# A change to a kernel

A Trainium2 kernel in raw Bass. Each change is traced through the code before it is run; then its result is given, and at the end why.

## The kernel

This version passes the check below. Parts that the changes do not touch are left out, as marked.

~~~python
from contextlib import ExitStack
import concourse.bass as bass
from concourse import mybir
ALU = mybir.AluOpType
ACT = mybir.ActivationFunctionType
F32 = mybir.dt.float32
F32R = mybir.dt.float32r
BF16 = mybir.dt.bfloat16
I32 = mybir.dt.int32
U32 = mybir.dt.uint32
U8 = mybir.dt.uint8
# ... lines 12 to 17 stand in the diff
    def __init__(self, eng, sem):
        self.eng, self.sem, self.base, self.k = eng, sem, 0, 0
    def on(self, eng):
        self.eng = eng
        return self
    def link(self, ins):
        self.k += 1
        ins.then_inc(self.sem, 1)
        self.eng.wait_ge(self.sem, self.base + self.k)
def adaln_block(nc, d, out):
    T, D = d["x"].shape
    B = d["cond"].shape[0]
    S = T // B
    C = d["cond"].shape[1]
    NT, KC, G = T // P, D // P, T // GT
    TG = GT // P
    NB = NT // B
    E1, _, M1 = d["W1"].shape
    MC = M1 // P
# ... lines 37 to 39 left out
    E2, _, H2 = d["w_gate"].shape
    HD = 16
    NH = D // HD
    HC = NH // KC
    VW = HD + 2
    LW = D + 2
    QT = S // P
    with ExitStack() as ctx:
        def sem(name):
            return ctx.enter_context(nc.semaphore(name))
        def sb(name, shape, dt=F32):
            return ctx.enter_context(nc.sbuf_tensor(name, shape, dt))
        ps = [ctx.enter_context(nc.psum_tensor(f"bank{i}", [P, GT], F32)) for i in range(8)]
        ident = sb("ident", [P, P])
        act_hi = sb("act_hi", [P, KC, T], F32R)
# ... lines 55 to 61 stand in the diff
        x_tok = d["x"].rearrange("(i p) d -> p i d", p=P)
        def transpose_stage(src):
            n0 = turns_done[0]
            turns_done[0] += KC * G
            with nc.Block() as block:
                @block.tensor
                def _(pe):
# ... lines 69 to 77 left out
                def _(act):
                    for u in range(KC * G):
                        k, g = u % KC, u // KC
                        act.wait_ge(turned, n0 + u + 1)
                        act.activation(act_hi[:, k, g * GT:(g + 1) * GT], ps[u % 4][:, :],
                                       ACT.Copy).then_inc(hi_done, 1)
                @block.vector
                def _(dve):
                    for u in range(KC * G):
                        k, g = u % KC, u // KC
                        sl = slice(g * GT, (g + 1) * GT)
                        dve.wait_ge(hi_done, n0 + u + 1)
                        dve.tensor_tensor(act_lo[:, k, sl], ps[u % 4][:, :], act_hi[:, k, sl],
                                          ALU.subtract).then_inc(lo_done, 1)
        def norm_rows(chain, act_req, act_ack, n_done, var_ap, tmp, eps, scale=1.0):
            chain.link(chain.eng.tensor_scalar(tmp, var_ap, scale, eps, ALU.mult, ALU.add))
            chain.eng.tensor_copy(tmp, tmp).then_inc(act_req, 1)
            chain.eng.wait_ge(act_ack, n_done)
            chain.link(chain.eng.reciprocal(tmp, tmp))
        def stage_gate1():
            loaded, tok_in, w_in = [sem(f"g1_xT{g}") for g in range(G)], sem("g1_x"), sem("g1_w")
# ... lines 99 to 104 stand in the diff
                    return st.enter_context(nc.sbuf_tensor(name, shape, dt))
                xT = sbl("g1_xTraw", [P, KC, T])
                xk = sbl("g1_xtok", [P, NT, D])
                junk = sbl("g1_junk", [P, D])
                wg = sbl("g1_wg", [P, KC, E1])
                rw = sbl("g1_rw", [P, KC])
                wgh, wgl = sbl("g1_wgh", [P, KC, E1], F32R), sbl("g1_wgl", [P, KC, E1], F32R)
                bia, bib = sbl("g1_ba", [P, E1]), sbl("g1_bb", [P, E1])
                gg = sbl("g1_gg", [C, E1])
                cT, cTb = sbl("g1_cT", [C, B]), sbl("g1_cTb", [C, B, P])
                ss, r = sbl("g1_ss", [P, NT]), sbl("g1_r", [P, NT])
# ... lines 116 to 123 stand in the diff
                    for g in range(G):
                        sp.dma_start(xT[:, :, g * GT:(g + 1) * GT],
                                     d["xT"].rearrange("(k p) t -> p k t", p=P)[:, :, g * GT:(g + 1) * GT]).then_inc(loaded[g], 16)
                    sp.dma_start(wg[:, :, :], d["wg_W"].rearrange("(k p) e -> p k e", p=P)).then_inc(w_in, 16)
                    sp.dma_start(rw[:, :], d["rms_w_cols"]).then_inc(w_in, 16)
                    sp.dma_start(bia[:, :], d["wg_b"].partition_broadcast(P)).then_inc(w_in, 16)
# ... lines 130 to 135 stand in the diff
                    pool.wait_ge(idn, 1)
                    pool.affine_select(out=ident[:, :], in_=ident[:, :], compare_op=ALU.not_equal, fill=1.0,
# ... lines 138 to 143 stand in the diff
                    act.wait_ge(tok_in, 16)
                    for i in range(NT):
                        if i:
                            act.wait_ge(sq, i)
                        act.activation(junk[:, :], xk[:, i, :], ACT.Square,
                                       accum_out=ss[:, i:i + 1]).then_inc(sq, 1)
                    act.wait_ge(root_in, 1)
# ... lines 151 to 154 left out
                def _(dve):
# ... lines 156 to 160 left out
                    dve.tensor_tensor(wgl[:, :, :], wg[:, :, :], wgh[:, :, :], ALU.subtract).then_inc(wready, 1)
                    dve.tensor_copy(cTb[:, :, :], cT[:, :].unsqueeze(2).to_broadcast([C, B, P])).then_inc(wready, 1)
# ... lines 163 to 181 left out
                    dve.tensor_tensor(z[:, :, :], z[:, :, :], mx[:, :].unsqueeze(2).to_broadcast([P, NT, E1]),
                                      ALU.subtract).then_inc(ein, 1)
                    dve.wait_ge(eout, 1)
                    ch.link(dve.tensor_reduce(sm[:, :], w8[:, :, :], AX.X, ALU.add))
                    ch.link(dve.reciprocal(sm[:, :], sm[:, :]))
                    ch.link(dve.tensor_tensor(w8[:, :, :], w8[:, :, :],
                                              sm[:, :].unsqueeze(2).to_broadcast([P, NT, E1]), ALU.mult))
                    for i in range(NT):
                        last = dve.max(top[:, i, :], w8[:, i, :])
                    ch.link(last)
                    for i in range(NT):
                        last = dve.max_index(idx[:, i, :], top[:, i, :], w8[:, i, :])
# ... lines 194 to 206 stand in the diff
                    for b in range(B):
                        last = pe.matmul(ps[1][:, b * E1:(b + 1) * E1], cTb[:, b, :], gg[:, :], start=True, stop=True)
                    last.then_inc(cbias, 1)
                    w2 = (wgh, wgl)
                    for i in range(NT):
                        if i % TG == 0:
                            pe.wait_ge(asplit, i // TG + 1)
                        for n, (k, (a, b)) in enumerate((k, p) for k in range(KC) for p in PASSES):
# ... lines 215 to 388 stand in the diff
                dve.tensor_tensor(lo, raw, hi, ALU.subtract).then_inc(done, 1)
        def stage_linear_attention():
            kvh = [ctx.enter_context(nc.sbuf_tensor(f"la_kv{h}", [P, B, KC, LW], F32R)) for h in "hl"]
            w_in, wsp = sem("la_win"), sem("la_wsplit")
            qps, qu, qm, qe = sem("la_qps"), sem("la_qu"), sem("la_qm"), sem("la_qe")
            kps, kt, ke, ks = sem("la_kps"), sem("la_kt"), sem("la_ke"), sem("la_ks")
            kvps, kvs, ones = sem("la_kvps"), sem("la_kvs"), sem("la_ones")
            with ExitStack() as st:
                def sbl(name, shape, dt=F32):
                    return st.enter_context(nc.sbuf_tensor(name, shape, dt))
# ... lines 399 to 407 left out
                def _(sp):
                    sp.dma_start(raw[:, :, :], d["Wqkv"].rearrange("(k p) n -> p k n", p=P)).then_inc(w_in, 16)
                    sp.dma_start(bq[:, :], d["bq_cols"]).then_inc(w_in, 16)
                    sp.dma_start(bkv[:, :], d["bqkv"][D:3 * D].partition_broadcast(P)).then_inc(w_in, 16)
                @block.tensor
                def _(pe):
# ... lines 414 to 430 left out
                    for i in range(NT):
# ... lines 432 to 434 left out
                        b0, first, fin = i // NB, i % NB == 0, i % NB == NB - 1
# ... lines 436 to 444 left out
                def _(act):
                    act.wait_ge(w_in, 48)
                    for n in range(NQ):
# ... lines 448 to 450 left out
                        act.activation(qu_sb[:, n % 2, :], ps[n % 2][:, :], ACT.Identity,
                                       bias=bq[:, n % KC:n % KC + 1]).then_inc(qu, 1)
# ... lines 453 to 466 left out
                def _(dve):
# ... lines 468 to 497 left out
                    for b in range(B):
                        dve.wait_ge(kvps, (b + 1) * NB)
                        for c in range(KC):
                            bank = ps[4 + 2 * (b % 2) + c][:, 0:LW]
# ... lines 502 to 504 left out
        def layer_norm(ch, dve, act_sems, src, stats, mv, rstd, gb, n_done, eps=1e-5):
# ... lines 506 to 520 left out
        def stage_linear_out(kvh):
            nps, nuse = sem("lo_ps"), sem("lo_used")
            req, ack, gin = sem("lo_req"), sem("lo_ack"), sem("lo_gin")
            with ExitStack() as st:
                def sbl(name, shape, dt=F32):
                    return st.enter_context(nc.sbuf_tensor(name, shape, dt))
# ... lines 527 to 531 left out
                def _(sp):
                    for n, name in enumerate(("g1", "be1")):
                        sp.dma_start(gb[:, n, :], d[name].partition_broadcast(P)).then_inc(gin, 16)
# ... lines 535 to 544 left out
                def _(act):
                    act.wait_ge(req, 1)
                    act.activation(rstd[:, :], rstd[:, :], ACT.Sqrt).then_inc(ack, 1)
# ... lines 548 to 559 left out
        def stage_feed_forward():
            w_in, wsp = sem("ff_win"), sem("ff_wsplit")
# ... lines 562 to 565 left out
            with ExitStack() as st:
                def sbl(name, shape, dt=F32):
                    return st.enter_context(nc.sbuf_tensor(name, shape, dt))
# ... lines 569 to 699 left out
                def _(sp):
                    for g in range(G):
                        sp.dma_start(xk[:, g * TG:(g + 1) * TG, :], x_tok[:, g * TG:(g + 1) * TG, :]).then_inc(xin[g], 16)
                @block.vector
                def _(dve):
                    for g in range(G):
                        sl = slice(g * TG, (g + 1) * TG)
                        dve.wait_ge(xin[g], 16)
                        dve.tensor_tensor(y[:, sl, :], y[:, sl, :], xk[:, sl, :], ALU.add).then_inc(radd, 1)
# ... lines 709 to 713 left out
                def sbl(name, shape, dt=F32):
                    return st.enter_context(nc.sbuf_tensor(name, shape, dt))
# ... lines 716 to 726 left out
                def _(sp):
                    for n, name in enumerate(("WqT", "WkT", "WvT")):
                        sp.dma_start(raw[:, n, :, :], d[name].rearrange("(k p) n -> p k n", p=P)).then_inc(w_in, 16)
                    sp.dma_start(m32[:, :, :], d["mask"].rearrange("(q p) t -> p q t", p=P)).then_inc(m_in, 16)
                @block.gpsimd
                def _(pool):
                    pool.memset(one[:, :], 1.0).then_inc(cset, 1)
                    pool.iota(rank[:, :], pattern=[[1, QT]], base=0, channel_multiplier=0,
                              allow_small_or_imprecise_dtypes=True).then_inc(cset, 1)
# ... lines 736 to 814 left out
        def stage_attention(kT, v_tok, n_live, live_at, mbias, pen, identb):
            names = ("dve", "built", "sps", "sub", "pex", "ptps", "ptev", "pvps", "pvuse", "alpha", "alex", "init", "used")
            dch, built, sps, sub, pex, ptps, ptev, pvps, pvuse, alpha, alex, init, used = (sem(f"at_{x}") for x in names)
            with ExitStack() as st:
                def sbl(name, shape, dt=F32):
                    return st.enter_context(nc.sbuf_tensor(name, shape, dt))
# ... lines 821 to 833 left out
                NSTEP = QT * KC
# ... lines 835 to 988 left out
                def sbl(name, shape, dt=F32):
                    return st.enter_context(nc.sbuf_tensor(name, shape, dt))
# ... lines 991 to 1000 left out
                def _(sp):
                    sp.dma_start(raw[:, :, :], d["WoT"].rearrange("(k p) n -> p k n", p=P)).then_inc(w_in, 16)
                    sp.dma_start(wc[:, :], d["WcT"]).then_inc(cin, 16)
                    sp.dma_start(cT[:, :], d["condT"]).then_inc(cin, 16)
                    sp.dma_start(bc[:, :], d["bc"].partition_broadcast(P)).then_inc(cin, 16)
                    sp.dma_start(rs[:, :], d["rms_scale"].partition_broadcast(P)).then_inc(cin, 16)
# ... lines 1007 to 1059 left out
                def sbl(name, shape, dt=F32):
                    return st.enter_context(nc.sbuf_tensor(name, shape, dt))
# ... lines 1062 to 1069 left out
                def _(sp):
                    sp.dma_start(gw[:, :], d["gate_w"]).then_inc(gin, 16)
# ... lines 1072 to 1129 left out
        def stage_experts2(comb):
            names = ("wsp", "dve", "hps", "sil", "h32", "hhi", "hsp", "ops", "used", "out")
            win = [sem(f"e2_win{n}") for n in range(2)]
            wsp, dch, hps, sil, h32d, hhi, hsp, ops, used, stored = (sem(f"e2_{x}") for x in names)
            LAG = 2
            NE = E2 + 1
            NW = 2 * KC * H2 + D
# ... lines 1137 to 1139 left out
            with ExitStack() as st:
                def sbl(name, shape, dt=F32):
                    return st.enter_context(nc.sbuf_tensor(name, shape, dt))
# ... lines 1143 to 1148 left out
                def _(sp):
                    def load(e, slot):
                        for name, o, c, n in (("w_gate", 0, KC, H2), ("w_up", OU, KC, H2), ("w_down", OD, 1, D)):
                            src = d[name].rearrange("e (c p) n -> p e c n", p=P)[:, bass.ds(e, 1), :, :]
                            sp.dma_start(raw[:, slot, o:o + c * n].rearrange("p (a c n) -> p a c n", a=1, c=c),
                                         src).then_inc(win[slot], 16)
# ... lines 1155 to 1170 left out
                def _(pe):
                    def up(s, step, e):
                        par, g = (s // G) % 2, s % G
# ... lines 1174 to 1182 left out
                    def down(s, step):
                        par = (s // G) % 2
# ... lines 1185 to 1212 left out
                def _(act):
                    act.nop().then_inc(sil, 2)
                    def body(s, step, *_):
                        if s is None:
                            return
                        act.wait_ge(hps, 2 * step + 1)
                        act.wait_ge(h32d, step + 1)
                        act.activation(sl_sb[:, s % 2, :], ps[s % 2][:, :], ACT.Silu).then_inc(sil, 1)
                    hidden_steps(act, body)
                @block.gpsimd
                def _(pool):
                    def body(s, step, *_):
                        if s is None:
                            return
                        pool.wait_ge(hhi, step + 1)
                        pool.tensor_tensor(hh[1][:, s % HS, :], h32[:, s % 2, :], hh[0][:, s % HS, :],
                                           ALU.subtract).then_inc(hsp, 1)
                    hidden_steps(pool, body)
                @block.vector
                def _(dve):
# ... lines 1233 to 1241 left out
                    def body(s, step, out_s, t, last_turn):
                        if s is not None:
                            dve.wait_ge(sil, step + 3)
                            dve.wait_ge(hps, 2 * step + 2)
                            if out_s is not None:
                                dve.wait_ge(hsp, step - 1)
                            dve.tensor_tensor(h32[:, s % 2, :], ps[2 + s % 2][:, :], sl_sb[:, s % 2, :],
                                              ALU.mult).then_inc(h32d, 1)
                            dve.wait_ge(h32d, step + 3)
                            dve.tensor_copy(hh[0][:, s % HS, :], h32[:, s % 2, :]).then_inc(hhi, 1)
                        if out_s is not None:
                            g = out_s % G
                            first = (step - LAG) * TG
                            for j in range(TG):
                                i = g * TG + j
                                dve.wait_ge(ops, first + j + 1)
                                dve.wait_ge(used, first + 1)
                                dve.scalar_tensor_tensor(out=y[:, i, :], in0=ps[4 + j][:, 0:D],
                                                         scalar=comb[:, i, bass.ds(2 * t + out_s // G, 1)],
                                                         in1=y[:, i, :], op0=ALU.mult, op1=ALU.add).then_inc(used, 1)
                            if g == G - 1 and s is not None:
                                par = out_s // G
                                if not (last_turn and par):
                                    chains[par].base, chains[par].k = t + 1, 0
                                    split(par, t + 2, chains[par])
# ... lines 1267 to 1272 stand in the diff
        stage_linear_out(kvh)
        transpose_stage(y)
        stage_feed_forward()
        stage_residual()
        transpose_stage(y)
        v_tok = sb("v_tok", [P, NT, D])
        with ExitStack() as st:
            def sbm(name, shape, dt=F32):
                return st.enter_context(nc.sbuf_tensor(name, shape, dt))
# ... lines 1282 to 1331 left out
~~~

## The check

Each version is built for the chip and then run in the instruction-level simulator with its race detector on. The run must end, and the outputs must be finite and agree with the reference within bounds. A version can fail by a data race, a semaphore race, a deadlock, NaN or inf, wrong values, a read of memory that it has not written, or a refusal by the build. The simulator fills memory that was never written with NaN and refuses most reads of bytes that still belong to an earlier tile.

## Change 1, to the kernel above

~~~diff
--- before.py
+++ after.py
@@ -12,6 +12,7 @@
 AX = mybir.AxisListType
 P = 128
 GT = 512
+ET = 256
 PASSES = ((0, 0), (0, 1), (1, 0))
 MASKED = -1e30
 class Chain:
@@ -55,7 +56,13 @@
         act_lo = sb("act_lo", [P, KC, T], F32R)
         actT = (act_hi, act_lo)
         y = sb("y", [P, NT, D])
-        cw = sb("cw", [P, NT, E1])
+        TILES = 2 * T // ET + 2 * (E1 - 2) + 2
+        LONG = (TILES + T // ET) * ET
+        x_rows = nc.dram_tensor("x_rows", [LONG, D], F32, kind="Internal").ap()
+        y_rows = nc.dram_tensor("y_rows", [LONG, D], F32, kind="Internal").ap()
+        top2 = sb("top2", [P, NT, 8])
+        place = sb("place", [P, NT, 2], U32)
+        tiles = sb("tiles", [P, 2, E1], I32)
         dve_chain = Chain(None, sem("dve_chain"))
         turned, hi_done, lo_done = sem("tr_turned"), sem("tr_hi"), sem("tr_lo")
         turns_done = [0]
@@ -99,6 +106,8 @@
             idn = sem("g1_ident")
             wready, asplit = sem("g1_wready"), sem("g1_split")
             sq, logit, cbias = sem("g1_sq"), sem("g1_logit"), sem("g1_cbias")
+            filled, selected, ranked, placed, scattered = (sem(f"g1_{x}") for x in (
+                "filled", "selected", "ranked", "placed", "scattered"))
             root_in, root, ein, eout = sem("g1_rootin"), sem("g1_root"), sem("g1_ein"), sem("g1_eout")
             with ExitStack() as st:
                 def sbl(name, shape, dt=F32):
@@ -116,8 +125,17 @@
                 bb = sbl("g1_bias", [P, B, E1])
                 z, w8 = sbl("g1_z", [P, NT, E1]), sbl("g1_w8", [P, NT, E1])
                 mx, sm = sbl("g1_mx", [P, NT]), sbl("g1_sm", [P, NT])
-                top, idx, idf = sbl("g1_top", [P, NT, 8]), sbl("g1_idx", [P, NT, 8], U32), sbl("g1_idf", [P, NT, 8])
-                io, oh = sbl("g1_iota", [P, E1]), sbl("g1_oh", [P, NT, E1])
+                top = top2
+                idx, idf = sbl("g1_idx", [P, NT, 8], U32), sbl("g1_idf", [P, NT, 8])
+                io = sbl("g1_iota", [P, E1])
+                oh = [sbl(f"g1_oh{n}", [P, NT, E1]) for n in range(2)]
+                sel, pos = sbl("g1_sel", [P, NT, E1]), sbl("g1_pos", [P, NT, E1])
+                selsum, cnt = sbl("g1_selsum", [P, E1]), sbl("g1_cnt", [P, E1])
+                thr, tri8 = sbl("g1_thr", [P, T // ET]), sbl("g1_tri8", [P, E1, E1])
+                cmp_, nt, bt = sbl("g1_cmp", [P, E1, T // ET]), sbl("g1_nt", [P, E1]), sbl("g1_bt", [P, E1])
+                pf = sbl("g1_pf", [P, NT, 2])
+                ones, tri = sbl("g1_ones", [P, P]), sbl("g1_tri", [P, P])
+                zero = sbl("g1_zero", [P, D])
                 block = st.enter_context(nc.Block())
                 @block.sync
                 def _(sp):
@@ -130,6 +148,12 @@
                     sp.dma_start(bib[:, :], d["gg_b"].partition_broadcast(P)).then_inc(w_in, 16)
                     sp.dma_start(gg[:, :], d["gg_W"]).then_inc(w_in, 16)
                     sp.dma_start(cT[:, :], d["condT"]).then_inc(w_in, 16)
+                    sp.wait_ge(idn, 8)
+                    rows = x_rows[0:TILES * ET, :].rearrange("(p n) d -> p n d", p=P)
+                    part = TILES * ET // P // 4
+                    for n in range(4):
+                        sp.dma_start(rows[:, n * part:(n + 1) * part, :],
+                                     zero[:, :].unsqueeze(1).to_broadcast([P, part, D])).then_inc(filled, 16)
                 @block.gpsimd
                 def _(pool):
                     pool.memset(ident[:, :], 0.0).then_inc(idn, 1)
@@ -138,6 +162,26 @@
                                        base=0, pattern=[[-1, P]], channel_multiplier=1).then_inc(idn, 1)
                     pool.iota(io[:, :], pattern=[[1, E1]], base=0, channel_multiplier=0,
                               allow_small_or_imprecise_dtypes=True).then_inc(idn, 1)
+                    pool.iota(thr[:, :], pattern=[[ET, T // ET]], base=0, channel_multiplier=0,
+                              allow_small_or_imprecise_dtypes=True).then_inc(idn, 1)
+                    pool.memset(ones[:, :], 1.0).then_inc(idn, 1)
+                    pool.memset(tri[:, :], 1.0).then_inc(idn, 1)
+                    pool.memset(tri8[:, :, :], 1.0).then_inc(idn, 1)
+                    pool.memset(zero[:, :], 0.0).then_inc(idn, 1)
+                    pool.wait_ge(idn, 8)
+                    pool.affine_select(out=tri[:, :], in_=tri[:, :], compare_op=ALU.is_gt, fill=0.0,
+                                       base=0, pattern=[[1, P]], channel_multiplier=-1).then_inc(idn, 1)
+                    pool.affine_select(out=tri8[:, :, :], in_=tri8[:, :, :], compare_op=ALU.is_gt, fill=0.0,
+                                       base=0, pattern=[[1, E1], [-1, E1]], channel_multiplier=0).then_inc(idn, 1)
+                    pool.wait_ge(filled, 16 * 4)
+                    pool.wait_ge(placed, 1)
+                    pool.wait_ge(tok_in, 16)
+                    for i in range(NT):
+                        for n in range(2):
+                            pool.indirect_dma_start(
+                                out=x_rows, out_offset=bass.IndirectOffsetOnAxis(ap=place[:, i, n:n + 1], axis=0),
+                                in_=xk[:, i, :], in_offset=None).then_inc(scattered, 16)
+                    pool.wait_ge(scattered, 16 * 2 * NT)
                 @block.scalar
                 def _(act):
                     act.dma_start(xk[:, :, :], x_tok).then_inc(tok_in, 16)
@@ -194,13 +238,32 @@
                     ch.link(last)
                     ch.link(dve.tensor_copy(idf[:, :, :], idx[:, :, :]))
                     dve.wait_ge(idn, 3)
+                    dve.wait_ge(idn, 10)
                     for n in range(2):
-                        ch.link(dve.tensor_tensor(oh[:, :, :], io[:, :].unsqueeze(1).to_broadcast([P, NT, E1]),
+                        ch.link(dve.tensor_tensor(oh[n][:, :, :], io[:, :].unsqueeze(1).to_broadcast([P, NT, E1]),
                                                   idf[:, :, n:n + 1].to_broadcast([P, NT, E1]), ALU.is_equal))
-                        dst = cw if n == 0 else oh
-                        ch.link(dve.tensor_tensor(dst[:, :, :], oh[:, :, :],
-                                                  top[:, :, n:n + 1].to_broadcast([P, NT, E1]), ALU.mult))
-                    ch.link(dve.tensor_tensor(cw[:, :, :], cw[:, :, :], oh[:, :, :], ALU.add))
+                    ch.link(dve.tensor_tensor(sel[:, :, :], oh[0][:, :, :], oh[1][:, :, :], ALU.add))
+                    dve.tensor_reduce(selsum[:, :], sel[:, :, :].rearrange("p i e -> p e i"), AX.X,
+                                      ALU.add).then_inc(selected, 1)
+                    dve.wait_ge(ranked, 1)
+                    ch.link(dve.tensor_copy(cnt[:, :], ps[2][:, NT * E1:(NT + 1) * E1]))
+                    ch.link(dve.tensor_tensor(cmp_[:, :, :], cnt[:, :].unsqueeze(2).to_broadcast([P, E1, T // ET]),
+                                              thr[:, :].unsqueeze(1).to_broadcast([P, E1, T // ET]), ALU.is_gt))
+                    ch.link(dve.tensor_reduce(nt[:, :], cmp_[:, :, :], AX.X, ALU.add))
+                    ch.link(dve.tensor_scalar(nt[:, :], nt[:, :], 2.0, None, ALU.max))
+                    ch.link(dve.tensor_tensor(tri8[:, :, :], tri8[:, :, :],
+                                              nt[:, :].unsqueeze(1).to_broadcast([P, E1, E1]), ALU.mult))
+                    ch.link(dve.tensor_reduce(bt[:, :], tri8[:, :, :], AX.X, ALU.add))
+                    ch.link(dve.tensor_scalar(bt[:, :], bt[:, :], 1.0, None, ALU.add))
+                    ch.link(dve.tensor_copy(tiles[:, 0, :], nt[:, :]))
+                    ch.link(dve.tensor_copy(tiles[:, 1, :], bt[:, :]))
+                    ch.link(dve.tensor_scalar(bt[:, :], bt[:, :], float(ET), None, ALU.mult))
+                    ch.link(dve.tensor_tensor(pos[:, :, :], ps[2][:, 0:NT * E1].rearrange("p (i e) -> p i e", i=NT),
+                                              bt[:, :].unsqueeze(1).to_broadcast([P, NT, E1]), ALU.add))
+                    for n in range(2):
+                        ch.link(dve.tensor_tensor(oh[n][:, :, :], oh[n][:, :, :], pos[:, :, :], ALU.mult))
+                        ch.link(dve.tensor_reduce(pf[:, :, n], oh[n][:, :, :], AX.X, ALU.add))
+                    dve.tensor_copy(place[:, :, :], pf[:, :, :]).then_inc(placed, 1)
                 @block.tensor
                 def _(pe):
                     pe.wait_ge(wready, 2)
@@ -215,174 +278,248 @@
                             last = pe.matmul(ps[0][:, i * E1:(i + 1) * E1], actT[a][:, k, i * P:(i + 1) * P],
                                              w2[b][:, k, :], start=n == 0, stop=n == 3 * KC - 1)
                     last.then_inc(logit, 1)
+                    pe.wait_ge(selected, 1)
+                    pe.matmul(ps[2][:, 0:NT * E1], tri[:, :], sel[:, :, :].rearrange("p i e -> p (i e)"),
+                              start=True, stop=False)
+                    for k in range(1, NT):
+                        pe.matmul(ps[2][:, k * E1:NT * E1], ones[:, :],
+                                  sel[:, 0:NT - k, :].rearrange("p i e -> p (i e)"), start=False, stop=k == NT - 1)
+                    pe.matmul(ps[2][:, NT * E1:(NT + 1) * E1], ones[:, :], selsum[:, :],
+                              start=False, stop=True, skip_group_check=True).then_inc(ranked, 1)
         def stage_experts1():
-            b3_in, b_in = sem("e1_b3in"), sem("e1_bin")
-            win, wsp, dch = [sem(f"e1_win{n}") for n in range(3)], sem("e1_wsplit"), sem("e1_dve")
+            win, wsp = [sem(f"e1_win{n}") for n in range(3)], sem("e1_wsplit")
+            wch = sem("e1_dve")
+            xin, xturned, xhi, xsp = sem("e1_xin"), sem("e1_xturned"), sem("e1_xhi"), sem("e1_xsplit")
             h_ps, evac, h_hi, h_s = sem("e1_hps"), sem("e1_evac"), sem("e1_hhi"), sem("e1_hsplit")
-            o_ps, o_used, cwt, b3d = sem("e1_ops"), sem("e1_oused"), sem("e1_cwt"), sem("e1_b3")
+            o_ps, o_add, stored, zeroed = sem("e1_ops"), sem("e1_oadd"), sem("e1_stored"), sem("e1_zeroed")
             O2, O3 = KC * M1, KC * M1 + MC * M1
             NW = O3 + MC * D
             PARTS = ((0, O2, KC), (O2, O3, MC), (O3, NW, MC))
             CH = 2 * MC
-            NS = 2 * G
-            NT0 = NT + 0
+            CP = CH // 2
+            TT = ET // P
+            assert TT * D == GT and 2 * ET == GT and KC * ET == GT
             with ExitStack() as st:
                 def sbl(name, shape, dt=F32):
                     return st.enter_context(nc.sbuf_tensor(name, shape, dt))
                 raw = sbl("e1_raw", [P, NW])
                 w = [[sbl(f"e1_w{p}{h}", [P, NW], F32R) for h in "hl"] for p in range(2)]
-                h1 = [sbl(f"e1_h1{h}", [P, MC, GT], F32R) for h in "hl"]
-                h2 = [sbl(f"e1_h2{h}", [P, MC, GT], F32R) for h in "hl"]
-                u = sbl("e1_u", [P, 4, GT])
+                h1 = [sbl(f"e1_h1{h}", [P, MC, ET], F32R) for h in "hl"]
+                h2 = [sbl(f"e1_h2{h}", [P, MC, ET], F32R) for h in "hl"]
+                u = sbl("e1_u", [P, CP, 2, ET])
+                xg, xs = sbl("e1_xg", [P, TT, D]), [sbl(f"e1_xs{h}", [P, KC, ET], F32R) for h in "hl"]
+                yo = sbl("e1_yo", [P, TT, D])
                 rawb, bias = sbl("e1_rawb", [P, 2, MC]), sbl("e1_bias", [P, 2, 2, MC])
-                b3s, cwT = sbl("e1_b3s", [E1, D]), sbl("e1_cwT", [E1, T])
+                rawb3, bias3 = sbl("e1_rawb3", [P, D]), sbl("e1_bias3", [P, 2, D])
                 block = st.enter_context(nc.Block())
-                def turns(eng, body):
+                def experts(eng, between, step):
+                    def turn(t, last):
+                        for par in range(2):
+                            e = bass.ds(2 * t + par, 1)
+                            count = eng.value_load(tiles[0:1, 0, e], min_val=2, max_val=T // ET)
+                            first = eng.value_load(tiles[0:1, 1, e], min_val=1, max_val=TILES - 2)
+                            step(first - 1, par, 1 - par, (t, par, last))
+                            between(t, par, last)
+                            with eng.Fori(1, count) as i:
+                                step(first - 1 + i, par, par, None)
                     with eng.Fori(0, E1 // 2 - 1) as t:
-                        body(t, False)
-                    body(E1 // 2 - 1, True)
+                        turn(t, False)
+                    turn(E1 // 2 - 1, True)
+                    count = eng.value_load(tiles[0:1, 0, E1 - 1:E1], min_val=2, max_val=T // ET)
+                    first = eng.value_load(tiles[0:1, 1, E1 - 1:E1], min_val=1, max_val=TILES - 2)
+                    return first - 1 + count
+                rows = lambda v, n: v.rearrange("(n j p) d -> p n j d", p=P, j=TT)[:, bass.ds(n, 1), :, :]
+                tile4 = lambda v: v[:, :, :].unsqueeze(1)
                 @block.sync
                 def _(sp):
-                    sp.dma_start(b3s[:, :], d["b3"]).then_inc(b3_in, 16)
-                    def load(e, wait):
+                    def load_weights(e):
                         for n, (name, (o, o_end, c)) in enumerate(zip(("W1", "W2", "W3"), PARTS)):
-                            if wait:
-                                sp.wait_ge(wsp, 3 * e + n - 2)
                             src = d[name].rearrange("e (c p) n -> p e c n", p=P)[:, bass.ds(e, 1), :, :]
                             sp.dma_start(raw[:, o:o_end].rearrange("p (a c n) -> p a c n", a=1, c=c),
                                          src).then_inc(win[n], 16)
                             if n == 0:
                                 for m in range(2):
                                     sp.dma_start(rawb[:, m:m + 1, :],
-                                                 d[f"b{m + 1}_cols"][:, bass.ds(e, 1), :]).then_inc(b_in, 16)
-                    load(0, False)
-                    with sp.Fori(1, E1) as e:
-                        load(e, True)
+                                                 d[f"b{m + 1}_cols"][:, bass.ds(e, 1), :]).then_inc(win[n], 16)
+                            if n == 2:
+                                sp.dma_start(rawb3[:, :], d["b3"].rearrange("e d -> (e d)")[bass.ds(e * D, D)]
+                                             .partition_broadcast(P)).then_inc(win[n], 16)
+                    def load_rows(n):
+                        sp.dma_start(tile4(xg), rows(x_rows, n)).then_inc(xin, 16)
+                    def store_rows(n):
+                        sp.wait_ge(o_add, n + 2)
+                        sp.dma_start(rows(y_rows, n), tile4(yo)).then_inc(stored, 16)
+                    def step(n, par, par3, _):
+                        sp.wait_ge(xturned, n + 1)
+                        load_rows(n + 2)
+                        store_rows(n)
+                    def between(t, par, last):
+                        if last:
+                            return
+                        e = 2 * t + par
+                        sp.wait_ge(wsp, 3 * (e + 2))
+                        load_weights(e + 2)
+                    load_weights(0)
+                    load_rows(1)
+                    sp.wait_ge(wsp, 3)
+                    load_weights(1)
+                    n = experts(sp, between, step)
+                    store_rows(n)
+                    sp.nop().then_inc(zeroed, 1)
+                    sp.wait_ge(stored, n * 16 + 32)
                 @block.tensor
                 def _(pe):
-                    for g in range(G):
-                        for j in range(TG):
-                            last = pe.transpose(ps[4 + g][0:E1, j * P:(j + 1) * P], cw[:, g * TG + j, :], ident[:, :])
-                        last.then_inc(cwt, 1)
-                    pe.wait_ge(o_used, G)
-                    pe.wait_ge(b3_in, 16)
-                    for i in range(NT):
-                        if i >= 4:
-                            pe.wait_ge(evac, i - 3)
-                        pe.matmul(ps[i % 4][:, 0:D], cwT[:, i * P:(i + 1) * P], b3s[:, :],
-                                  start=True, stop=True).then_inc(b3d, 1)
-                    def hidden(wt, o, kc, src, tok, number, deps):
+                    def turn_rows(n):
+                        pe.wait_ge(xin, (n + 1) * 16)
+                        for k in range(KC):
+                            for j in range(TT):
+                                last = pe.transpose(ps[5][:, k * ET + j * P:k * ET + (j + 1) * P],
+                                                    xg[:, j, k * P:(k + 1) * P], ident[:, :])
+                        last.then_inc(xturned, 1)
+                    def hidden(wt, o, kc, src, n, half):
                         for m in range(MC):
-                            pe.wait_ge(evac, NT + number + m - 3)
+                            c = half * MC + m
+                            if m % 2 == 0:
+                                pe.wait_ge(evac, n * CH + c + 2)
+                            bank = ps[c // 2][:, (c % 2) * ET:(c % 2 + 1) * ET]
                             for k in range(kc):
-                                if deps is not None and m == 0:
-                                    pe.wait_ge(h_s, 4 + deps + k + 1)
-                                for n, (a, b) in enumerate(PASSES):
-                                    last = pe.matmul(ps[m % 4][:, :],
-                                                     wt[a][:, o + k * M1 + m * P:o + k * M1 + (m + 1) * P],
-                                                     src[b][:, k, tok], start=k + n == 0,
-                                                     stop=k == kc - 1 and n == 2)
+                                if half and m == 0 and k % 2 == 0:
+                                    pe.wait_ge(h_s, (n + 1) * CP + k // 2 + 1)
+                                for i, (a, b) in enumerate(PASSES):
+                                    last = pe.matmul(bank, wt[a][:, o + k * M1 + m * P:o + k * M1 + (m + 1) * P],
+                                                     src[b][:, k, :], start=k + i == 0, stop=k == kc - 1 and i == 2)
                             last.then_inc(h_ps, 1)
-                    def layer3(wt, number, tiles):
-                        pe.wait_ge(h_s, 4 + number + MC)
-                        for j in range(TG):
-                            pe.wait_ge(o_used, tiles + j + 1)
-                            for n, (k, (a, b)) in enumerate((k, p) for k in range(MC) for p in PASSES):
-                                last = pe.matmul(ps[4 + j][:, 0:D], h2[a][:, k, j * P:(j + 1) * P],
+                    def layer3(wt, n):
+                        pe.wait_ge(h_s, (n + 1) * CP)
+                        pe.wait_ge(o_add, n + 1)
+                        for j in range(TT):
+                            for i, (k, (a, b)) in enumerate((k, p) for k in range(MC) for p in PASSES):
+                                last = pe.matmul(ps[4][:, j * D:(j + 1) * D], h2[a][:, k, j * P:(j + 1) * P],
                                                  wt[b][:, O3 + k * D:O3 + (k + 1) * D],
-                                                 start=n == 0, stop=n == 3 * MC - 1)
-                            last.then_inc(o_ps, 1)
-                    def body(t, _):
-                        for s in range(NS):
-                            par, g = s // G, s % G
-                            number = (t * NS + s) * CH
-                            if g == 0:
-                                pe.wait_ge(wsp, (2 * t + par + 1) * 3)
-                            hidden(w[par], 0, KC, actT, slice(g * GT, (g + 1) * GT), number, None)
-                            if s:
-                                layer3(w[(s - 1) // G], number - MC, (t * NS + s - 1) * TG)
-                            hidden(w[par], O2, MC, h1, slice(0, GT), number + MC, number)
-                        layer3(w[1], (t + 1) * NS * CH - MC, ((t + 1) * NS - 1) * TG)
-                    turns(pe, body)
+                                                 start=i == 0, stop=i == 3 * MC - 1)
+                        last.then_inc(o_ps, 1)
+                    def step(n, par, par3, at):
+                        if at is not None:
+                            pe.wait_ge(wsp, (2 * at[0] + at[1] + 1) * 3)
+                        pe.wait_ge(xsp, n + 1)
+                        hidden(w[par], 0, KC, xs, n, 0)
+                        layer3(w[par3], n)
+                        turn_rows(n + 1)
+                        hidden(w[par], O2, MC, h1, n, 1)
+                    turn_rows(0)
+                    pe.wait_ge(zeroed, 5)
+                    n = experts(pe, lambda *_: None, step)
+                    layer3(w[1], n)
                 @block.scalar
                 def _(act):
-                    for i in range(NT):
-                        act.wait_ge(b3d, i + 1)
-                        act.activation(y[:, i, :], ps[i % 4][:, 0:D], ACT.Copy).then_inc(evac, 1)
-                    def body(t, _):
-                        for s in range(NS):
-                            par = s // G
-                            if s % G == 0:
-                                act.wait_ge(wsp, (2 * t + par + 1) * 3)
-                            for c in range(CH):
-                                number = (t * NS + s) * CH + c
-                                act.wait_ge(h_ps, number + 1)
-                                act.wait_ge(h_s, number + 1)
-                                act.activation(u[:, c % 4, :], ps[c % 4][:, :], ACT.Relu,
-                                               bias=bias[:, par, c // MC, c % MC:c % MC + 1])\
-                                   .then_inc(evac, 1)
-                    turns(act, body)
+                    act.nop().then_inc(evac, CH)
+                    def rows_hi(n):
+                        act.wait_ge(xturned, n + 1)
+                        act.activation(xs[0][:, :, :], ps[5][:, :].rearrange("p (k t) -> p k t", k=KC),
+                                       ACT.Copy).then_inc(xhi, 1)
+                    def step(n, par, par3, at):
+                        if at is not None:
+                            act.wait_ge(wsp, (2 * at[0] + at[1] + 1) * 3)
+                        for c in range(CH):
+                            if c == MC:
+                                rows_hi(n + 1)
+                            act.wait_ge(h_ps, n * CH + c + 1)
+                            if c % 2 == 0:
+                                act.wait_ge(h_s, n * CP + c // 2 + 1)
+                            act.activation(u[:, c // 2, c % 2, :], ps[c // 2][:, (c % 2) * ET:(c % 2 + 1) * ET],
+                                           ACT.Relu, bias=bias[:, par, c // MC, c % MC:c % MC + 1]).then_inc(evac, 1)
+                    rows_hi(0)
+                    experts(act, lambda *_: None, step)
                 @block.gpsimd
                 def _(pool):
-                    for c in range(4):
-                        pool.memset(u[:, c, :], 0.0).then_inc(h_s, 1)
-                    def body(t, _):
-                        for s in range(NS):
-                            for c in range(CH):
-                                number = (t * NS + s) * CH + c
-                                h = (h1, h2)[c // MC]
-                                pool.wait_ge(h_hi, number + 1)
-                                pool.tensor_tensor(h[1][:, c % MC, :], u[:, c % 4, :], h[0][:, c % MC, :],
-                                                   ALU.subtract).then_inc(h_s, 1)
-                    turns(pool, body)
+                    for v in (h2[0][:, :, :], h2[1][:, :, :], w[1][0][:, O3:NW], w[1][1][:, O3:NW]):
+                        pool.memset(v.bitcast(F32), 0.0).then_inc(zeroed, 1)
+                    pool.memset(bias3[:, 1, :], 0.0).then_inc(zeroed, 1)
+                    pool.nop().then_inc(h_s, CP)
+                    def step(n, par, par3, _):
+                        for c in range(CP):
+                            h = (h1, h2)[c // (CP // 2)]
+                            k = 2 * (c % (CP // 2))
+                            pool.wait_ge(h_hi, n * CP + c + 1)
+                            pool.tensor_tensor(h[1][:, k:k + 2, :], u[:, c, :, :], h[0][:, k:k + 2, :],
+                                               ALU.subtract).then_inc(h_s, 1)
+                    experts(pool, lambda *_: None, step)
                 @block.vector
                 def _(dve):
-                    ch = Chain(dve, dch)
-                    for g in range(G):
-                        dve.wait_ge(cwt, g + 1)
-                        dve.tensor_copy(cwT[:, g * GT:(g + 1) * GT], ps[4 + g][0:E1, :]).then_inc(o_used, 1)
+                    ch = Chain(dve, wch)
+                    dve.nop().then_inc(o_add, 1)
+                    dve.nop().then_inc(stored, 16)
                     def split_weights(par, e, n):
                         o, o_end, _ = PARTS[n]
-                        dve.wait_ge(win[n], 16 * (e + 1))
+                        dve.wait_ge(win[n], (e + 1) * (48, 16, 32)[n])
                         if n == 0:
-                            dve.wait_ge(b_in, 32 * (e + 1))
                             ch.link(dve.tensor_copy(bias[:, par, :, :], rawb[:, :, :]))
+                        if n == 2:
+                            ch.link(dve.tensor_copy(bias3[:, par, :], rawb3[:, :]))
                         ch.link(dve.tensor_copy(w[par][0][:, o:o_end], raw[:, o:o_end]))
                         dve.tensor_tensor(w[par][1][:, o:o_end], raw[:, o:o_end], w[par][0][:, o:o_end],
                                           ALU.subtract).then_inc(wsp, 1)
+                    def rows_lo(n):
+                        dve.wait_ge(xhi, n + 1)
+                        dve.tensor_tensor(xs[1][:, :, :], ps[5][:, :].rearrange("p (k t) -> p k t", k=KC),
+                                          xs[0][:, :, :], ALU.subtract).then_inc(xsp, 1)
+                    def hi(n, c):
+                        h = (h1, h2)[c // (CP // 2)]
+                        k = 2 * (c % (CP // 2))
+                        dve.wait_ge(evac, (n + 1) * CH + 2 * c + 2)
+                        dve.tensor_copy(h[0][:, k:k + 2, :], u[:, c, :, :]).then_inc(h_hi, 1)
+                    def output(n, par3):
+                        dve.wait_ge(o_ps, n + 1)
+                        dve.wait_ge(stored, (n + 1) * 16)
+                        dve.tensor_tensor(yo[:, :, :], ps[4][:, :].rearrange("p (j d) -> p j d", j=TT),
+                                          bias3[:, par3, :].unsqueeze(1).to_broadcast([P, TT, D]),
+                                          ALU.add).then_inc(o_add, 1)
+                    def step(n, par, par3, at):
+                        def next_weights(part):
+                            if at is not None and not (at[2] and at[1]):
+                                if part == 0:
+                                    ch.base, ch.k = before + (2 * at[0] + at[1]) * 5, 0
+                                split_weights(1 - par, 2 * at[0] + at[1] + 1, part)
+                        for c in range(CP // 2):
+                            hi(n, c)
+                        next_weights(0)
+                        output(n, par3)
+                        rows_lo(n + 1)
+                        next_weights(1)
+                        for c in range(CP // 2, CP):
+                            hi(n, c)
+                        next_weights(2)
                     for n in range(3):
                         split_weights(0, 0, n)
                     before = ch.k
-                    def hi(number, c):
-                        h = (h1, h2)[c // MC]
-                        dve.wait_ge(evac, NT + number + c + 1)
-                        dve.tensor_copy(h[0][:, c % MC, :], u[:, c % 4, :]).then_inc(h_hi, 1)
-                    def add_tiles(t, s):
-                        g = s % G
-                        tiles = (t * NS + s) * TG
-                        dve.wait_ge(o_used, tiles + TG)
-                        for j in range(TG):
-                            i = g * TG + j
-                            dve.wait_ge(o_ps, tiles + j + 1)
-                            dve.scalar_tensor_tensor(out=y[:, i, :], in0=ps[4 + j][:, 0:D],
-                                                     scalar=cw[:, i, bass.ds(2 * t + s // G, 1)],
-                                                     in1=y[:, i, :], op0=ALU.mult, op1=ALU.add)\
-                               .then_inc(o_used, 1)
-                    def body(t, last):
-                        ch.base, ch.k = before + t * 2 * 4, 0
-                        for s in range(NS):
-                            par, g = s // G, s % G
-                            number = (t * NS + s) * CH
-                            if g and not (last and par):
-                                split_weights(1 - par, 2 * t + par + 1, g - 1)
-                            for c in range(MC):
-                                hi(number, c)
-                            if s:
-                                add_tiles(t, s - 1)
-                            for c in range(MC, CH):
-                                hi(number, c)
-                        add_tiles(t, NS - 1)
-                    turns(dve, body)
+                    rows_lo(0)
+                    dve.wait_ge(zeroed, 5)
+                    n = experts(dve, lambda *_: None, step)
+                    output(n, 1)
+        def stage_combine():
+            gathered, added = [sem(f"co_in{g}") for g in range(G)], sem("co_add")
+            with ExitStack() as st:
+                two = st.enter_context(nc.sbuf_tensor("co_two", [P, NT, 2, D], F32))
+                block = st.enter_context(nc.Block())
+                @block.gpsimd
+                def _(pool):
+                    for i in range(NT):
+                        for n in range(2):
+                            pool.indirect_dma_start(
+                                out=two[:, i, n, :], out_offset=None, in_=y_rows,
+                                in_offset=bass.IndirectOffsetOnAxis(ap=place[:, i, n:n + 1], axis=0))\
+                                .then_inc(gathered[i // TG], 16)
+                @block.vector
+                def _(dve):
+                    for g in range(G):
+                        dve.wait_ge(gathered[g], 16 * 2 * TG)
+                        for i in range(g * TG, (g + 1) * TG):
+                            dve.tensor_scalar(y[:, i, :], two[:, i, 0, :], top2[:, i, 0:1], None,
+                                              ALU.mult).then_inc(added, 1)
+                        dve.wait_ge(added, (g + 1) * TG)
+                        for i in range(g * TG, (g + 1) * TG):
+                            dve.scalar_tensor_tensor(out=y[:, i, :], in0=two[:, i, 1, :], scalar=top2[:, i, 1:2],
+                                                     in1=y[:, i, :], op0=ALU.mult, op1=ALU.add)
         def weights_split(dve, ch, pairs, done):
             for raw, hi, lo in pairs:
                 ch.link(dve.tensor_copy(hi, raw))
@@ -1267,6 +1404,7 @@
                     hidden_steps(dve, body)
         stage_gate1()
         stage_experts1()
+        stage_combine()
         qp = [sb(f"qp{h}", [P, KC, T], F32R) for h in "hl"]
         transpose_stage(y)
         kvh = stage_linear_attention()
~~~

### Trace

1. Hunks in order.
 - `ET = 256`.
 - `cw` goes; `x_rows`, `y_rows` (DRAM), `top2`, `place`, `tiles` come.
 - Gate stage: semaphores `filled`, `selected`, `ranked`, `placed`, `scattered`; tiles `oh[2]`, `sel`, `pos`, `tri`, `tri8`, `zero` and others.
 - Sync zero-fills `x_rows`; Pool builds constants and scatters `xk`.
 - DVE computes tile counts, starts and places; PE ranks in `ps[2]`.
 - `stage_experts1` is rewritten over 256-row tiles: banks 0-3 hidden halves, `ps[4]` output, `ps[5]` transposes.
 - `stage_combine` gathers into `co_two` and forms `y`; its call is added.

2. Shapes. `KC * ET == GT` gives KC=2, so D=256 and TT=2. The old `split_weights(..., g - 1)` for three parts fits G=4, so T=2048 and NT=16. The sizes of E1 and M1 are not printed; E1=8 and MC=4 (CH=8, CP=4) are taken as working values. TILES=16+12+2=30; LONG=38*256.

3. Can the tile total exceed the fill? Each count is at most 2048 and they sum to 4096. Two full experts plus six at the minimum of 2 give 16+12=28. The last step is n=27, and its `load_rows(n + 2)` reads tile 29, the last filled one. The bound of `first` is 28 and i is at most 7, so the static extreme is tile 36 of 38. Closed.

4. Constants on Pool. `idn` reaches 8 at the `zero` memset; Pool waits for 8 before the selects, which make 10. Sync waits 8 before the fill, and DVE waits 10 before `selected`, so PE's reads of `tri`, `ones` and `sel` are ordered by that chain.

5. Ranking. `tri[q,p]` is 1 where p>q, a strict prefix inside a token tile. Matmul k adds `sel[:, 0:NT-k]` at columns from `k*E1`, so token tile i receives all earlier ones. The counts land at columns 128-135 with `start=False`. The Trainium skill's PSUM page says the first `start` clears the bank's bits, so this overwrites untouched columns. `skip_group_check` covers this last matmul; the subrange matmuls before it rest on the group check, which is not shown.

6. Placement. `cmp_` counts thresholds 0, 256, ... below `cnt`, giving the ceiling; the maximum with 2 follows. `tri8[e,e']` is 1 for e'<e, so `bt` is 1 plus earlier tiles. `place` is `bt*256 + rank`. Links separate each dependent DVE operation, and `placed` rides the final copy. Pool waits `filled` 64, `placed` and `tok_in`, then scatters 32 times and waits 512. Closed.

7. Weights. `win[0]` gets 16+32=48 per expert, `win[1]` 16, `win[2]` 32, matching `(48, 16, 32)[n]`. Load e+2 waits `wsp` 3*(e+2), so `raw` is free. `before` is 2+1+2=5, and the base for expert e is 5+5e. For e=6, base 35 covers experts 0 to 6. The chain matches.

8. Are weights overwritten while used? In the first step of expert e, `next_weights(0)` follows `hi(n, 1)`, which waits `evac` (n+1)*8+4. ACT thus finished step n-1, and PE too. `next_weights(2)` follows `output`, whose `o_ps` n+1 shows `layer3(w[par3], n)` is complete. Closed. The initial zeros in `h2` and `w[1]` are waited for by `zeroed` 5 on PE and DVE.

9. Row pipeline. Step n loads tile n+2 after `xturned` n+1; PE turns it at `xin` (n+2)*16, with one load in flight. `rows_hi(n + 1)` writes `xs[0]` only after `xturned` n+2, which follows half 0 of step n on PE. `ps[5]` is rewritten after `xsp` n+1. Each party takes the whole bank in turn.

10. Output. `o_add` starts at 1 and `stored` at 16. `output(n)` waits `stored` (n+1)*16; `store_rows(n)` waits `o_add` n+2. The last store of tile 28 gives 16+29*16=480, equal to `n * 16 + 32` for n=28. `o_ps` is incremented only after both j halves, and `layer3(wt, n)` first waits `o_add` n+1, so DVE never reads `ps[4]` under a PE write. Sync's late `zeroed` increment follows every wait of 5 through `o_add`. No cycle appears: the load precedes the blocking store wait.

11. Hidden banks. The output is now `ps[c // 2][:, (c % 2) * ET:(c % 2 + 1) * ET]`, so c=0 and c=1 share bank 0. PE waits only at even m: `pe.wait_ge(evac, n * CH + c + 2)`. For n=0, c=0 this is evac 2, already met by the initial 8. PE finishes m=0, increments `h_ps` to 1, and starts m=1 in columns 256-511 of bank 0 with no wait.

12. What does ACT do meanwhile? For c=0 it waits `h_ps` `n * CH + c + 1` = 1 and `h_s` 1, the latter met by Pool's `nop` of CP. It then runs Relu on `ps[0][:, 0:256]`. Does anything hold ACT until `h_ps` 2, or PE's m=1 until evac 9? The odd m carries no evac wait, and the only extra waits are `wsp` and `xsp`, passed at the head of the step. Nothing orders ACT's read of bank 0 against PE's matmuls into bank 0.

13. Do disjoint columns excuse it? The Trainium skill's PSUM page says two engines on one bank and quadrant collide whatever the columns, and measured it for a PE write against a ScalarE read: an error is raised and reads mostly come back wrong. All 128 partitions are used by both. In a middle trip, n=5, c=2: ACT reads bank 1 at `h_ps` 43 while PE writes c=3 into it. Half 1 repeats this: at m=0, k waits on `h_s` may delay c=4, but c=5 follows with no wait while ACT reads c=4. The overlap recurs for each even c.

14. Does the even wait protect the other side? It asks for the evacuation of c and c+1 of the previous step, so the next round's first write is ordered; only the read of the even half beside the odd half's writes is open.

15. Remaining buffers. `u` is rewritten by ACT after `h_s` n*4+c//2+1, Pool's read of the step before. `h1` and `h2` are rewritten after evac of step n, hence after their PE readers. In `stage_combine` each group waits 16*2*4=128, and `added` orders the accumulation. Addresses and data agree throughout.

16. Weighing. Arithmetic, counts and buffer lifetimes trace clean. The one found fault is the shared bank: ACT's read of the even half is unordered against PE's write of the odd half, met in step 0 of the experts. The forecast is a PSUM bank conflict reported as a data race; the doubt is whether the detector works per bank or per address, in which case the rest would pass.

Verdict before the run: it fails with a data race (chance of passing: 36 in 100).

### Result

The version failed with a data race.

~~~text
PsumBankConflict: PSUM bank conflict (core 0): Activation READ(bank0) and the earlier PE WRITE(bank0) both use PSUM bank 0, partitions 0-31, and nothing orders them: the earlier instruction is PE instruction #131 and engine Activation is only synchronized with PE instructions through #125.
Prior Instruction I-935 :  PE Matmult out=[dt.float32@bank0_set+256:[[512, 128], [1, 256]]] in=[dt.float32r@e1_xsh_set+256:[[512, 128], [1, 256]], dt.float32r@e1_w0l_set+640:[[4096, 128], [1, 128]]] start_tensor_calc=False stop_tensor_calc=True tile_size=(128, 128) tile_position=(0, 0)  update:S[e1_hps]++1
Current Instruction I-2190 : ACT Activation wait:S[e1_hsplit]>=R[Activation_tmp_2187] out=[dt.float32@e1_u_set:[[2048, 128], [1, 256]]] in=[dt.float32@bank0_set:[[512, 128], [1, 256]], dt.float32@e1_bias_set:[[16, 128], [1, 1]], 1, 0] func=ActivationFunctionType.Relu  update:S[e1_evac]++1
~~~

## Why change 1 failed

Another version passed the same check. Against the failing version (the hunks that bear on the fault; 8 others are left out):

~~~diff
--- before.py
+++ after.py
@@ -423,8 +424,8 @@
                         for c in range(CH):
                             if c == MC:
                                 rows_hi(n + 1)
-                            act.wait_ge(h_ps, n * CH + c + 1)
                             if c % 2 == 0:
+                                act.wait_ge(h_ps, n * CH + c + 2)
                                 act.wait_ge(h_s, n * CP + c // 2 + 1)
                             act.activation(u[:, c // 2, c % 2, :], ps[c // 2][:, (c % 2) * ET:(c % 2 + 1) * ET],
                                            ACT.Relu, bias=bias[:, par, c // MC, c % MC:c % MC + 1]).then_inc(evac, 1)
~~~

The rule comes from the message and the Trainium skill's PSUM page: two engines on one bank and quadrant need an order, even at disjoint columns.

`ps[c // 2][:, (c % 2) * ET:(c % 2 + 1) * ET]` puts hidden columns c=0 and c=1 in bank 0. PE waits on `evac` only under `if m % 2 == 0:`, so m=1 follows m=0 unheld. ACT's only wait on these matmuls is `act.wait_ge(h_ps, n * CH + c + 1)`, which is 1 at n=0, c=0.

In half 0 each m takes KC × 3 = 6 matmuls. PE #125 is therefore the last of m=0, the point ACT is synchronized with. PE #131 is the last of m=1, I-935. It writes `bank0_set+256` from weight offset 640 = 512 + 128, while I-2190 reads columns 0-255.

Before the change `ps[m % 4]` gave each m a whole bank, reused only after its `evac`.

The repair moves the wait under `if c % 2 == 0:` as `act.wait_ge(h_ps, n * CH + c + 2)`, so both halves are written before either is read. PE's existing even wait covers reuse. This is a cure.

The skill page measured a TensorE write against a ScalarE read on one bank and quadrant: `PSUM_COLLISION`, mostly wrong data. A chip would be harmed whenever the two overlap.

The trace in hindsight. The forecast was right, and for the right cause. Steps 11 to 13 decided it: one bank for c=0 and c=1, ACT released at `h_ps` 1, odd m unheld. Step 13's middle value recounts, 5*8+2+1 = 43, as does step 14's even wait.

Step 16's doubt is settled: the detector reports by bank, with the columns disjoint. The message also fixes M1 = 512, MC = 4 and CP = 4, and the row length 4096 agrees with D = 256. E1 = 8 remains a working guess under steps 3 and 5, and step 5's matmul group check rested on unseen behaviour. The failing version was not run past this conflict.

To carry over. When a change packs two matmul outputs into one PSUM bank and quadrant, check that the reader of the first half waits for the increment of the last write into that bank, or that the write of the second half waits for that read, and that the next write waits for both reads.
